# A change to a kernel

A Trainium2 kernel in raw Bass. Each change is traced through the code before it is run; then its result is given, and at the end why.

## The inputs

The reference program's inputs, by name, type and shape:

~~~text
x: float32 [16, 128, 256]
ctx_2048: float32 [16, 128, 256]
mask_BxS2_bk0: bool [16, 128]
L0_attn_ln_g: float32 [256]
L0_attn_ln_b: float32 [256]
L0_attn_Wq: float32 [256, 256]
L0_attn_bq: float32 [256]
L0_attn_Wk: float32 [256, 256]
L0_attn_bk: float32 [256]
L0_attn_Wv: float32 [256, 256]
L0_attn_bv: float32 [256]
L0_attn_Wo: float32 [256, 256]
L0_attn_bo: float32 [256]
L0_xattn_norm_w: float32 [256]
L0_xattn_wq: float32 [256, 256]
L0_xattn_wk: float32 [256, 256]
L0_xattn_wv: float32 [256, 256]
L0_xattn_wo: float32 [256, 256]
L0_xattn_wg: float32 [256, 256]
L0_ffn_gate_w: float32 [8, 256]
L0_ffn_wd: float32 [8, 64, 256]
L0_ffn_bd: float32 [8, 64]
L0_ffn_wu: float32 [8, 256, 64]
L0_ffn_bu: float32 [8, 256]
L0_ffn_ws_d: float32 [64, 256]
L0_ffn_bs_d: float32 [64]
L0_ffn_ws_u: float32 [256, 64]
L0_ffn_bs_u: float32 [256]
~~~

## The kernel

This version passes the check below. Parts that the changes do not touch are left out, as marked.

~~~python
import concourse.bass as bass
from concourse import mybir
from contextlib import ExitStack
F32 = mybir.dt.float32
BF16 = mybir.dt.bfloat16
U8 = mybir.dt.uint8
ALU = mybir.AluOpType
ACT = mybir.ActivationFunctionType
AX = mybir.AxisListType
NB = 16
P = 128
D = 256
KC = D // P
NH = 16
DH = D // NH
NR = 4
NE = 8
BD = 64
EC = NE * BD // P
SCALE = DH ** -0.5
BIG = -1.0e30
EPS_LN = 1e-5
EPS_RMS = 1e-6
def decoder_layer(nc, x, ctx_in, mask, cols_in, rows_in, wa_in, wo_a_in, wb_in, wdn_in, wup_in, wsu_in,
                  bsd_in, out):
    es = ExitStack()
    with es:
        def sb(name, shape, dt=F32):
            return es.enter_context(nc.sbuf_tensor(name, shape, dt))
        def sem(name):
            return es.enter_context(nc.semaphore(name))
        identf = sb("identf", [P, P])
        identb = sb("identb", [P, P], BF16)
        ones = sb("ones", [P, P])
        onesb = sb("onesb", [P, P], BF16)
        neg_half = sb("neg_half", [P, 2])
        causal = sb("causal", [P, P], BF16)
        head_row = sb("head_row", [P, NH, P], BF16)
        parity = sb("parity", [P, 2])
        expert_row = sb("expert_row", [P, EC, P], BF16)
        wa = sb("wa", [P, KC, 3, D])
        wo_a = sb("wo_a", [P, KC, D])
        wb = sb("wb", [P, KC, 5, D])
# ... lines 44 to 47 left out
        g_col, b_col, nw_col = (vecs[:, i * KC:(i + 1) * KC] for i in range(3))
# ... lines 49 to 54 left out
        row_bc = sb("row_bc", [P, 2, D])
        mask_u8 = sb("mask_u8", [NB, P], U8)
        mask_f = sb("mask_f", [NB, P])
        valid = sb("valid", [P, NB])
        none_valid = sb("none_valid", [P, NB])
        key_cols = sb("key_cols", [P, NB, 3])
        x_in = [sb(f"x_in{i}", [P, D]) for i in range(2)]
        c_in = [sb(f"c_in{i}", [P, D]) for i in range(2)]
        x_bo = [sb(f"x_bo{i}", [P, D]) for i in range(2)]
        xn = sb("xn", [P, D])
        t1 = sb("t1", [P, 2, KC, P])
        t2 = sb("t2", [P, 2, KC, P])
        q_a, q_b = (sb(n, [P, KC, 2, P]) for n in ("q_a", "q_b"))
        k_a, k_b = (sb(n, [P, KC, P]) for n in ("k_a", "k_b"))
        v_a = sb("v_a", [P, 8, 3, DH])
        v_b = [sb(f"v_b{i}", [P, 8, 3, DH]) for i in range(2)]
        den_a = sb("den_a", [P, 3, DH])
        den_b = [sb(f"den_b{i}", [P, 3, DH]) for i in range(2)]
        cols = [sb(f"cols{i}", [P, 3]) for i in range(2)]
        mdiag = [sb(f"mdiag{i}", [P, P], BF16) for i in range(2)]
        nm_a, nm_b = (sb(n, [P, NH], BF16) for n in ("nm_a", "nm_b"))
        nmt_a, nmt_b = (sb(n, [P, P], BF16) for n in ("nmt_a", "nmt_b"))
        e_a, e_b = (sb(n, [P, NR, 2, 2, P]) for n in ("e_a", "e_b"))
# ... lines 78 to 104 left out
        S = es.enter_context(nc.psum_tensor("S", [P, NR, 2, 2, P], F32))
        G = [es.enter_context(nc.psum_tensor(f"G{i}", [P, 512], F32)) for i in range(4)]
        m_in, vec_in, wa_ld, wv_ld, wo_ld, wb_ld, wc_ld = (
            sem(n) for n in "m_in vec_in wa_ld wv_ld wo_ld wb_ld wc_ld".split())
        x_ld = [sem(f"x_ld{i}") for i in range(2)]
        c_ld = [sem(f"c_ld{i}") for i in range(2)]
        out_st = [sem(f"out_st{i}") for i in range(2)]
        k_pool, k_fill, k_dve, k_pe, k_ready = (sem(n) for n in "k_pool k_fill k_dve k_pe k_ready".split())
        (xn_ve, xn_rs, xn_ok, xbo_ok, t1_mm, t1_sb, qa_mm, ka_mm, qa_sb, ka_sb, v_mm, v_sb, sma_mm, nma_ok,
         mta_mm, mta_sb, sta_mm, ea_ok, em_ok, sa_mm, oa_mm, oa_sb, woa_mm, ya_ok, vea_ok, rsa_ok,
         xr_ok) = (sem(n) for n in (
             "xn_ve xn_rs xn_ok xbo_ok t1_mm t1_sb qa_mm ka_mm qa_sb ka_sb v_mm v_sb sma_mm nma_ok "
             "mta_mm mta_sb sta_mm ea_ok em_ok sa_mm oa_mm oa_sb woa_mm ya_ok vea_ok rsa_ok "
             "xr_ok").split())
        (col_ok, bm_ok, tx_mm, tx_sb, kb_mm, kb_sb, qb_mm, qb_sb, gb_mm, gate_ok, smb_mm, nmb_ok, mtb_mm, mtb_sb,
         stb_mm, eb_ok, sb_mm, ob_mm, ob_sb, wob_mm, zb_ok, veb_ok, rsb_ok, x2_ok, x2b_ok) = (
             sem(n) for n in (
                 "col_ok bm_ok tx_mm tx_sb kb_mm kb_sb qb_mm qb_sb gb_mm gate_ok smb_mm nmb_ok mtb_mm mtb_sb "
                 "stb_mm eb_ok sb_mm ob_mm ob_sb wob_mm zb_ok veb_ok rsb_ok x2_ok x2b_ok").split())
        (ty_mm, ty_sb, dn2_mm, lgt_sb, dn1_mm, lt_mm, lg_ok, gap_ok, rth_ok, comb_ok, ct_mm, ct_sb,
         h_ok, ce_mm, hc_ok, up_mm, yc_ok, vec_ok, rsc_ok, out_ok) = (sem(n) for n in (
             "ty_mm ty_sb dn2_mm lgt_sb dn1_mm lt_mm lg_ok gap_ok rth_ok comb_ok ct_mm ct_sb "
             "h_ok ce_mm hc_ok up_mm yc_ok vec_ok rsc_ok out_ok").split())
        def wait(eng, signal, n):
            if isinstance(n, int):
                n = min(n, NB)
                if n <= 0:
                    return
            eng.wait_ge(signal, n)
        def schedule(eng, step):
            for s in (0, 1):
                step(s, s % 2)
            with eng.Fori(2, NB - 3, 2) as i:
                step(i, 0)
                step(i + 1, 1)
            for s in range(NB - 2, NB + 2):
                step(s, s % 2)
        def live(s, lag):
            return not isinstance(s, int) or 0 <= s - lag < NB
        block = es.enter_context(nc.Block())
        @block.sync
        def _(sp):
            def load_x(b, p):
                sp.dma_start(x_in[p][:, :], x[bass.ds(b, 1), :, :].rearrange("a t d -> (a t) d")).then_inc(x_ld[p], 16)
            def load_c(b, p):
                sp.dma_start(c_in[p][:, :], ctx_in[bass.ds(b, 1), :, :].rearrange("a t d -> (a t) d")).then_inc(c_ld[p], 16)
            load_x(0, 0)
            sp.dma_start(vecs[:, :], cols_in).then_inc(vec_in, 16)
            sp.dma_start(wa[:, :, 0:2, :], wa_in[:, :, 0:2, :]).then_inc(wa_ld, 16)
            sp.dma_start(wa[:, :, 2, :], wa_in[:, :, 2, :]).then_inc(wv_ld, 16)
            load_c(0, 0)
            load_x(1, 1)
            sp.dma_start(wb[:, :, :, :], wb_in).then_inc(wb_ld, 16)
            def step(s, p):
                if not isinstance(s, int) or s + 2 < NB:
                    wait(sp, xn_ok, s + 1)
                    wait(sp, xbo_ok, s + 1)
                    load_x(s + 2, p)
                if not isinstance(s, int) or s + 1 < NB:
                    sp.wait_ge(t1_mm, s + 1)
                    load_c(s + 1, 1 - p)
                if live(s, 2):
                    wait(sp, out_ok, s - 1)
                    sp.dma_start(out[bass.ds(s - 2, 1), :, :].rearrange("a t d -> (a t) d"),
                                 o_out[p][:, :]).then_inc(out_st[p], 16)
            schedule(sp, step)
            for p in range(2):
                sp.wait_ge(out_st[p], 16 * NB // 2)
        @block.gpsimd
        def _(pool):
            gp = nc.gpsimd
            gp.memset(identf[:, :], 0.0)
            gp.memset(identb[:, :], 0.0).then_inc(k_pool, 1)
            pool.wait_ge(k_pool, 1)
            gp.affine_select(out=identf[:, :], in_=identf[:, :], compare_op=ALU.not_equal, fill=1.0,
# ... lines 180 to 199 left out
            def rstd(ve, rs, ve_ok, rs_ok, n):
                wait(pool, ve_ok, n)
                gp.tensor_tensor(rs[:, :], ve[:, :], neg_half[:, 0:rs.shape[1]], ALU.pow).then_inc(rs_ok, 1)
            def residual(n, p):
                wait(pool, ya_ok, n - 2)
                gp.tensor_tensor(x_bo[p][:, :], x_in[p][:, :], row_bc[:, 0, :], ALU.add).then_inc(xbo_ok, 1)
# ... lines 206 to 208 left out
            def step(s, p):
                if live(s + 1, 0):
                    rstd(ve_x, rs_x, xn_ve, xn_rs, s + 2)
                if isinstance(s, int) and s == 0:
                    pool.wait_ge(k_ready, 1)
                    residual(1, 0)
                if live(s + 1, 0):
                    residual(s + 2, 1 - p)
                if live(s, 0):
                    wait(pool, ob_mm, s - 1)
                    gp.tensor_copy(cols[p][:, :], key_cols[:, bass.ds(s, 1), :].rearrange("p a c -> p (a c)")).then_inc(col_ok, 1)
                    wait(pool, col_ok, s + 1)
                    gp.tensor_tensor(mdiag[p][:, :], identb[:, :], cols[p][:, 2:3].to_broadcast([P, P]), ALU.mult)
                if live(s, 2):
                    rstd(ve_b, rs_b, veb_ok, rsb_ok, s - 1)
                    wait(pool, x2_ok, s - 1)
                    wait(pool, yc_ok, s - 2)
                    gp.tensor_tensor(x2_b[:, :], x2[:, :], row_bc[:, 1, :], ALU.add).then_inc(x2b_ok, 1)
                if live(s, 0):
                    wait(pool, ea_ok, s + 1)
                    gp.tensor_tensor(den_b[p][:, 0::2, :], den_a[:, 0::2, :],
                                     cols[p][:, 1:2].unsqueeze(1).to_broadcast([P, 2, DH]), ALU.mult).then_inc(bm_ok, 1)
                    gp.affine_select(out=e_a[:, :, :, :, :].rearrange("p r c a q -> p (r c a) q"),
                                     in_=e_a[:, :, :, :, :].rearrange("p r c a q -> p (r c a) q"),
# ... lines 233 to 240 left out
        def _(act):
            ac = nc.scalar
            act.dma_start(mask_u8[:, :], mask).then_inc(m_in, 16)
            act.dma_start(rows[:, :, :], rows_in).then_inc(wo_ld, 16)
            act.dma_start(wo_a[:, :, :], wo_a_in).then_inc(wo_ld, 16)
# ... lines 246 to 248 left out
            act.dma_start(wup[:, :, :], wup_in).then_inc(wc_ld, 16)
            act.wait_ge(k_fill, 1)
            ac.activation(warm[:, :], neg_half[:, 0:1], ACT.Exp)
            act.wait_ge(vec_in, 16)
            def first_t(s):
                act.wait_ge(t1_mm, s + 1)
                if live(s, 0):
                    for k in range(KC):
                        last = ac.activation(t1[:, 0, k, :], G[2][:, k * P:(k + 1) * P], ACT.Identity,
                                             scale=g_col[:, k:k + 1], bias=b_col[:, k:k + 1])
                if live(s, 1):
                    last = ac.activation(t1[:, 1, :, :].rearrange("p k t -> p (k t)"), G[2][:, 256:512], ACT.Copy)
                last.then_inc(t1_sb, 1)
            def keys_a(n):
                wait(act, ka_mm, n)
                for c in range(KC):
                    last = ac.activation(k_a[:, c, :], G[1][:, c * P:(c + 1) * P], ACT.Identity,
                                         bias=bk_col[:, c:c + 1])
                last.then_inc(ka_sb, 1)
            first_t(0)
            keys_a(1)
            def step(s, p):
                A, B, B2 = live(s, 0), live(s, 1), live(s, 2)
                def turned_maxima_b():
                    wait(act, mtb_mm, s)
                    ac.activation(nmt_b[0:NH, :], S[0:NH, 0, 0, 0, 0:64].bitcast(BF16), ACT.Copy).then_inc(mtb_sb, 1)
                if isinstance(s, int) and s == 1:
# ... lines 276 to 288 left out
                if B:
                    wait(act, tx_mm, s)
                    wait(act, gb_mm, s - 1)
                    for k in range(KC):
                        last = ac.activation(t2[:, 0, k, :], G[2][:, k * P:(k + 1) * P], ACT.Copy,
                                             scale=nw_col[:, k:k + 1])
                    last.then_inc(tx_sb, 1)
                    wait(act, kb_mm, s)
                    ac.activation(k_b[:, :, :].rearrange("p c t -> p (c t)"), G[0][:, 0:256], ACT.Copy).then_inc(kb_sb, 1)
                if A:
                    wait(act, mta_mm, s + 1)
                    ac.activation(nmt_a[0:NH, :], S[0:NH, 0, 0, 0, 0:64].bitcast(BF16), ACT.Copy).then_inc(mta_sb, 1)
                if live(s + 1, 0) or live(s + 1, 1):
                    first_t(s + 1)
                if B2:
                    wait(act, ty_mm, s - 1)
                    ac.activation(t2[:, 1, :, :].rearrange("p k t -> p (k t)"), G[1][:, 0:256], ACT.Copy).then_inc(ty_sb, 1)
                if B:
                    wait(act, gb_mm, s)
                    wait(act, zb_ok, s - 1)
                    ac.activation(gate[:, :], G[3][:, 0:256], ACT.Tanh, scale=0.5).then_inc(gate_ok, 1)
                if B2:
                    wait(act, dn2_mm, s - 1)
                    ac.activation(lg_t[BD:BD + NE, :], G[1][BD:BD + NE, 0:P], ACT.Copy).then_inc(lgt_sb, 1)
                    ac.activation(hs[0:BD, :], G[1][0:BD, 0:P], ACT.Gelu, bias=bsd_col[:, :])
                    wait(act, gap_ok, s - 1)
                    ac.activation(rth[:, :], gap[:, :], ACT.Tanh, scale=0.5).then_inc(rth_ok, 1)
                    if B and not A:
                        turned_maxima_b()
# ... lines 318 to 331 left out
                if B:
                    wait(act, stb_mm, s)
                    ac.activation(e_b[:, :, :, :, :].rearrange("p r c a q -> p (r c a q)"),
                                  S[:, :, :, :, :].rearrange("p r c a q -> p (r c a q)"), ACT.Exp,
                                  scale=SCALE, bias=cols[1 - p][:, 2:3]).then_inc(eb_ok, 1)
            schedule(act, step)
        @block.vector
        def _(dve):
            v = nc.vector
            def set_up():
                for k in range(KC):
                    v.tensor_scalar(bq_par[:, k, :], parity[:, :], bq_col[:, k:k + 1], None, ALU.mult)
                    v.tensor_scalar(bvb[:, k, :], ones[:, :], bv_col[:, k:k + 1], None, ALU.mult)
                dve.wait_ge(m_in, 16)
                v.tensor_copy(mask_f[:, :], mask_u8[:, :]).then_inc(k_dve, 1)
                dve.wait_ge(k_pe, 1)
                v.tensor_copy(valid[:, :], G[0][:, 0:NB]).then_inc(k_dve, 1)
                dve.drain()
                v.tensor_copy(key_cols[:, :, 0], valid[:, :])
                queries_a(1)
            def set_up_rows():
                dve.wait_ge(k_pe, 2)
                v.tensor_scalar(none_valid[:, :], G[1][:, 0:NB], 0.5, None, ALU.is_lt)
                dve.drain()
                v.tensor_tensor(key_cols[:, :, 1], none_valid[:, :], valid[:, :], ALU.max)
                dve.drain()
                v.tensor_scalar(key_cols[:, :, 2], key_cols[:, :, 1], -BIG, BIG, ALU.mult, ALU.add)
                v.tensor_copy(row_bc[:, :, :].rearrange("p a n -> p (a n)"), G[3][:, :]).then_inc(k_ready, 1)
            def stats(y, st, mv, ve, ve_ok, rms=False):
                v.bn_stats(st[:, :], y)
                dve.drain()
                v.bn_aggr(mv[:, :], st[:, :])
                dve.drain()
                last = v.tensor_scalar(ve[:, 0:1], mv[:, 1:2], EPS_LN, None, ALU.add)
                if rms:
                    last = v.tensor_scalar(ve[:, 1:2], mv[:, 1:2], 1.0 + EPS_RMS, EPS_RMS * EPS_LN, ALU.mult, ALU.add)
                last.then_inc(ve_ok, 1)
            def first_norm(n, p, loaded):
                dve.wait_ge(x_ld[p], loaded)
                stats(x_in[p][:, :], st_x, mv_x, ve_x, xn_ve)
                wait(dve, xn_rs, n)
                if not isinstance(n, int) or n > 1:
                    dve.wait_ge(t1_mm, n - 1)
                v.tensor_scalar(xn[:, :], x_in[p][:, :], mv_x[:, 0:1], rs_x[:, :], ALU.subtract, ALU.mult).then_inc(xn_ok, 1)
            def queries_a(n):
                wait(dve, qa_mm, n)
                wait(dve, sta_mm, n - 1)
                for c in range(KC):
                    for a in range(2):
                        last = v.tensor_scalar(q_a[:, c, a, :], G[3][:, c * P:(c + 1) * P], parity[:, a:a + 1],
                                               bq_par[:, c, a:a + 1], ALU.mult, ALU.add)
                last.then_inc(qa_sb, 1)
            for tile, value in ((neg_half, -0.5), (ones, 1.0), (onesb, 1.0),
                                (comb3_t, 0.0), (hs, 0.0), (nmt_a, 0.0), (nmt_b, 0.0)):
                v.memset(tile[:, :], value)
            for tile, value in ((v_a, 0.0), (v_b[0], 0.0), (v_b[1], 0.0)):
# ... lines 388 to 390 left out
            dve.drain()
            v.memset(den_a[:, 1:2, :], 0.0).then_inc(k_fill, 1)
            dve.wait_ge(k_pool, 2)
            v.reduce_sum(parity[:, :], identf[:, :].rearrange("p (r a d) -> p a r d", a=2, d=DH), axis=AX.XY)
            first_norm(1, 0, 16)
            dve.wait_ge(vec_in, 16)
            set_up()
            def router(n):
                wait(dve, lt_mm, n)
                v.tensor_copy(lg[:, :], G[2][:, 0:NE]).then_inc(lg_ok, 1)
                dve.drain()
                v.max(top8[:, :], lg[:, :])
                largest, second = top8[:, 0:1], top8[:, 1:2]
                dve.drain()
                v.tensor_tensor(gap[:, :], largest, second, ALU.subtract).then_inc(gap_ok, 1)
                v.tensor_scalar(is_second[:, :], lg[:, :], second, None, ALU.is_equal)
                v.tensor_tensor(above[:, :], largest, second, ALU.is_gt)
                v.tensor_scalar(is_largest[:, :], lg[:, :], largest, 2.0, ALU.is_equal, ALU.mult)
                dve.drain()
                v.tensor_tensor_scan(count[:, :], ones[:, 0:NE], is_second[:, :], above[:, :], ALU.mult, ALU.add)
                dve.drain()
                v.scalar_tensor_tensor(out=taken[:, :], in0=count[:, :], scalar=2.0, in1=is_second[:, :],
                                       op0=ALU.is_le, op1=ALU.mult)
                dve.drain()
                v.scalar_tensor_tensor(out=chosen[:, :], in0=lg[:, :], scalar=second, in1=taken[:, :],
                                       op0=ALU.is_gt, op1=ALU.add)
                dve.drain()
                v.scalar_tensor_tensor(out=side[:, :], in0=is_largest[:, :], scalar=1.0, in1=chosen[:, :],
                                       op0=ALU.subtract, op1=ALU.mult)
                dve.drain()
                wait(dve, rth_ok, n)
                for dst in (comb[:, :], comb3[:, 0, :]):
                    v.scalar_tensor_tensor(out=dst, in0=side[:, :], scalar=rth[:, :], in1=chosen[:, :],
                                           op0=ALU.mult, op1=ALU.add)
                dve.drain()
                v.tensor_tensor(crest[:, :], comb[:, :], comb3[:, 0, :], ALU.subtract)
                dve.drain()
                v.tensor_copy(comb3[:, 1, :], crest[:, :])
                dve.drain()
                v.tensor_tensor(comb3[:, 2, :], crest[:, :], comb3[:, 1, :], ALU.subtract).then_inc(comb_ok, 1)
            def step(s, p):
                A, B, B2 = live(s, 0), live(s, 1), live(s, 2)
                def add_c(n):
                    wait(dve, up_mm, n)
                    wait(dve, x2b_ok, n)
                    v.tensor_tensor(y_c[:, :], G[2][:, 0:256], x2_b[:, :], ALU.add).then_inc(yc_ok, 1)
                    dve.drain()
                    stats(y_c[:, :], st_c, mv_c, ve_c, vec_ok)
                def norm_c(n, p):
                    wait(dve, rsc_ok, n)
                    if not isinstance(n, int) or n >= 3:
                        dve.wait_ge(out_st[p], 8 * n - 8 - 8 * p)
                    v.tensor_scalar(o_out[p][:, :], y_c[:, :], mv_c[:, 0:1], rs_c[:, :], ALU.subtract, ALU.mult).then_inc(out_ok, 1)
                def queries_b():
                    wait(dve, qb_mm, s)
                    for a in range(2):
                        last = v.tensor_scalar(q_b[:, :, a, :], G[3][:, 0:256].rearrange("p (c t) -> p c t", c=KC),
                                               parity[:, a:a + 1], None, ALU.mult)
                    last.then_inc(qb_sb, 1)
                def maxima_b():
                    wait(dve, smb_mm, s)
                    v.tensor_reduce(nm_b[:, :], S[:, :, :, :, :].rearrange("p r c a k -> p (r c a) k"),
                                    op=ALU.max, axis=AX.X, negate=True).then_inc(nmb_ok, 1)
# ... lines 454 to 469 left out
                if B2:
                    wait(dve, wob_mm, s - 1)
                    v.scalar_tensor_tensor(out=z_b[:, :], in0=gate[:, :], scalar=1.0, in1=G[1][:, 0:256],
                                           op0=ALU.add, op1=ALU.mult).then_inc(zb_ok, 1)
                    if B and not A:
                        queries_b()
# ... lines 476 to 481 left out
                    queries_b()
                if B2 and not B:
                    norm_c(s - 2, 1 - p)
                if B2:
                    wait(dve, rsb_ok, s - 1)
                    wait(dve, x2b_ok, s - 2)
                    v.tensor_scalar(x2[:, :], y_b[:, :], mv_b[:, 0:1], rs_b[:, :], ALU.subtract, ALU.mult).then_inc(x2_ok, 1)
                if B and not A:
                    maxima_b()
                if B2:
                    router(s - 1)
                    wait(dve, ct_mm, s - 1)
                    v.tensor_copy(comb3_t[0:3 * NE, :], G[2][0:3 * NE, 0:64].bitcast(BF16))
                    v.tensor_scalar(hs[BD:BD + NE, :], G[2][0:NE, 64:192], 0.5, None, ALU.mult).then_inc(ct_sb, 1)
                if live(s + 1, 0):
                    queries_a(s + 2)
# ... lines 498 to 513 left out
                if A:
                    wait(dve, woa_mm, s + 1)
                    wait(dve, xbo_ok, s + 1)
                    v.tensor_tensor(y_a[:, :], G[1][:, 0:256], x_bo[p][:, :], ALU.add).then_inc(ya_ok, 1)
                    dve.drain()
                    stats(y_a[:, :], st_a, mv_a, ve_a, vea_ok, rms=True)
                    wait(dve, rsa_ok, s + 1)
                    v.tensor_scalar(xr[:, :], y_a[:, :], mv_a[:, 0:1], rs_a[:, 1:2], ALU.subtract, ALU.mult).then_inc(xr_ok, 1)
                    v.tensor_scalar(x1[p][:, :], y_a[:, :], mv_a[:, 0:1], rs_a[:, 0:1], ALU.subtract, ALU.mult)
            schedule(dve, step)
        @block.tensor
        def _(pe):
            mm = nc.tensor.matmul
            def project_t(dst, w, i, src, a):
                for m in range(KC):
                    for k in range(KC):
                        last = mm(dst[:, m * P:(m + 1) * P], w[:, k, i, m * P:(m + 1) * P], src[:, a, k, :],
                                  start=(k == 0), stop=(k == KC - 1))
                return last
            def project(dst, src, w, i):
                for k in range(KC):
                    last = mm(dst, src[:, k, :], w[:, k, i, :], start=(k == 0), stop=(k == KC - 1))
                return last
            def high(t):
                return t.bitcast(BF16)
            def scores_for_max(q, k, mask_l, mask_r):
                for r in range(NR):
                    mm(S[:, r, :, :, :].rearrange("p c a k -> p (c a) k"), mask_l,
                       mask_r.unsqueeze(1).to_broadcast([P, 4, P]), start=True, stop=False, skip_group_check=True)
                for c in range(KC):
                    for a in range(2):
                        for r in range(NR):
                            g = slice(32 * r, 32 * r + 32)
                            last = mm(S[:, r, c, a, :], high(q[g, c, a, :])[:, 1::2], high(k[g, c, :])[:, 1::2],
                                      start=False, stop=True, skip_group_check=True)
                return last
            def scores_t(q, k, nmt, c):
                for r in range(NR):
                    for a in range(2):
                        mm(S[:, r, c, a, :], head_row[:, 4 * r + 2 * c + a, :], nmt[:, :],
                           start=(c == 0 and a == 0), stop=False, skip_group_check=True)
                for r in range(NR):
                    g = slice(32 * r, 32 * r + 32)
                    last = mm(S[:, r, c, :, :], k[g, c, :], q[g, c, :, :], start=False, stop=True,
                              skip_group_check=True)
                return last
            def values(dst, v_, e):
                for c in range(KC):
                    for a in range(2):
                        for r in range(NR):
                            last = mm(dst[32 * r:32 * r + 32, c * P:(c + 1) * P],
                                      v_[:, 4 * c + r, a:a + 2, :].rearrange("p a d -> p (a d)"), e[:, r, c, a, :],
                                      start=(a == 0), stop=(a == 1))
                return last
            def sums(dst, e, den):
                for a in range(2):
                    for r in range(NR):
                        last = mm(dst[32 * r:32 * r + 32, 0:256].rearrange("p (c q) -> p c q", c=KC),
                                  den[:, a:a + 2, :].rearrange("p a d -> p (a d)"), e[:, r, :, a, :],
                                  start=(a == 0), stop=(a == 1))
                return last
            def turn(dst, src):
                for k in range(KC):
                    last = nc.tensor.transpose(dst[:, k * P:(k + 1) * P], src[:, k * P:(k + 1) * P], identf[:, :])
                return last
            def first_t(s, p):
                if live(s, 0):
                    wait(pe, xn_ok, s + 1)
                    last = turn(G[2][:, 0:256], xn)
                if live(s, 1):
                    pe.wait_ge(c_ld[1 - p], 8 * (s - 1) + 16 - 8 * (1 - p))
                    last = turn(G[2][:, 256:512], c_in[1 - p])
                last.then_inc(t1_mm, 1)
            def query_a(s):
                pe.wait_ge(t1_sb, s + 1)
                project_t(G[3][:, 0:256], wa, 0, t1, 0).then_inc(qa_mm, 1)
            def key_a(s):
                project_t(G[1][:, 0:256], wa, 1, t1, 0).then_inc(ka_mm, 1)
            pe.wait_ge(k_pool, 2)
            first_t(0, 0)
            pe.wait_ge(k_dve, 1)
            nc.tensor.transpose(G[0][:, 0:NB], mask_f[:, :], identf[0:NB, 0:NB]).then_inc(k_pe, 1)
            pe.wait_ge(wa_ld, 16)
            query_a(0)
            key_a(0)
            def set_up_rows():
                pe.wait_ge(k_dve, 2)
                pe.wait_ge(ka_sb, 1)
                mm(G[1][:, 0:NB], ones[:, :], valid[:, :], start=True, stop=True)
                pe.wait_ge(wo_ld, 32)
                mm(G[3][:, 0:D], ones[0:1, :], rows[:, 0, :], start=True, stop=False)
                for k in range(KC):
                    mm(G[3][:, 0:D], bvb[:, k, :], wo_a[:, k, :], start=False, stop=(k == KC - 1))
                mm(G[3][:, D:2 * D], ones[0:1, :], rows[:, 1, :], start=True, stop=True).then_inc(k_pe, 1)
            def step(s, p):
                A, B, B2 = live(s, 0), live(s, 1), live(s, 2)
                if isinstance(s, int) and s == 0:
                    pe.wait_ge(wv_ld, 16)
                    pe.wait_ge(k_dve, 2)
                    pe.wait_ge(k_pool, 6)
                if isinstance(s, int) and s == 1:
                    pe.wait_ge(wb_ld, 16)
                    pe.wait_ge(wc_ld, 64)
                def maxima_b():
                    wait(pe, qb_sb, s)
                    wait(pe, kb_sb, s)
                    wait(pe, ea_ok, s + 1)
                    wait(pe, bm_ok, s)
                    scores_for_max(q_b, k_b, onesb[:, :], mdiag[1 - p][:, :]).then_inc(smb_mm, 1)
                def up(n, part):
                    if part == 0:
                        wait(pe, ct_sb, n)
                        mm(G[2][:, 0:256], hs[:, :], wsu[:, :], start=True, stop=False)
                        return
                    wait(pe, hc_ok, n)
                    for j in range(EC):
                        last = mm(G[2][:, 0:256], hc[:, j, :], wup[:, j, :], start=False, stop=(j == EC - 1))
                    last.then_inc(up_mm, 1)
                def turn_maxima_b():
                    wait(pe, nmb_ok, s)
                    nc.tensor.transpose(S[0:NH, 0, 0, 0, 0:64].bitcast(BF16), nm_b[:, :], identb[:, :]).then_inc(mtb_mm, 1)
                if A or B:
                    pe.wait_ge(t1_sb, s + 1)
                    wait(pe, oa_sb, s)
                if A:
                    last = project(G[0][:, 0:256], t1[:, 0, :, :], wa, 2)
                if B:
                    last = project(G[0][:, 256:512], t1[:, 1, :, :], wb, 3)
                if A or B:
                    last.then_inc(v_mm, 1)
                if A and not B2:
                    wait(pe, qa_sb, s + 1)
                    wait(pe, ka_sb, s + 1)
                    wait(pe, ea_ok, s)
                    scores_for_max(q_a, k_a, identb[:, :], causal[:, :]).then_inc(sma_mm, 1)
                if isinstance(s, int) and s == 0:
                    set_up_rows()
                if B:
                    wait(pe, yc_ok, s - 2)
                    wait(pe, xr_ok, s)
                    turn(G[2][:, 0:256], xr).then_inc(tx_mm, 1)
                if B2:
                    wait(pe, eb_ok, s - 1)
# ... lines 657 to 663 left out
                if A and B2:
                    wait(pe, qa_sb, s + 1)
                    wait(pe, ka_sb, s + 1)
                    wait(pe, eb_ok, s - 1)
                    scores_for_max(q_a, k_a, identb[:, :], causal[:, :]).then_inc(sma_mm, 1)
                if B:
                    pe.wait_ge(v_sb, s + 1)
                    project_t(G[0][:, 0:256], wb, 2, t1, 1).then_inc(kb_mm, 1)
                if B2:
                    wait(pe, ob_sb, s - 1)
                    project(G[1][:, 0:256], o_b, wb, 4).then_inc(wob_mm, 1)
                if B:
                    wait(pe, tx_sb, s)
                    wait(pe, ob_sb, s - 1)
                    wait(pe, oa_sb, s)
                    project_t(G[3][:, 0:256], wb, 0, t2, 0).then_inc(qb_mm, 1)
                if A:
                    wait(pe, nma_ok, s + 1)
                    nc.tensor.transpose(S[0:NH, 0, 0, 0, 0:64].bitcast(BF16), nm_a[:, :], identb[:, :]).then_inc(mta_mm, 1)
                if live(s + 1, 0) or live(s + 1, 1):
                    wait(pe, tx_sb, s)
                    first_t(s + 1, 1 - p)
                if A:
                    wait(pe, mta_sb, s + 1)
                    scores_t(q_a, k_a, nmt_a, 0)
                if B and not A:
                    maxima_b()
                if B2:
                    wait(pe, x2_ok, s - 1)
                    wait(pe, zb_ok, s - 1)
                    turn(G[1][:, 0:256], x2).then_inc(ty_mm, 1)
                if B:
                    wait(pe, qb_sb, s)
                    project(G[3][:, 0:256], t2[:, 0, :, :], wb, 1).then_inc(gb_mm, 1)
                if B2:
                    wait(pe, ty_sb, s - 1)
                    for k in range(KC):
                        last = mm(G[1][0:BD + NE, 0:P], wdn[:, k, NE * BD:], t2[:, 1, k, :], start=(k == 0), stop=(k == KC - 1))
                    last.then_inc(dn2_mm, 1)
                    wait(pe, kb_sb, s)
                    for j in range(EC):
                        if j == (2 if A else 1):
                            wait(pe, lgt_sb, s - 1)
                            pe.wait_ge(t1_sb, min(s + 2, NB + 1) if isinstance(s, int) else s + 2)
                            wait(pe, tx_sb, s)
                            mm(G[2][:, 0:NE], lg_t[BD:BD + NE, :], identf[BD:BD + NE, BD:BD + NE],
                               start=True, stop=True).then_inc(lt_mm, 1)
                        for k in range(KC):
                            last = mm(G[0][:, j * P:(j + 1) * P], wdn[:, k, j * P:(j + 1) * P], t2[:, 1, k, :],
                                      start=(k == 0), stop=(k == KC - 1))
                    last.then_inc(dn1_mm, 1)
                if A:
                    scores_t(q_a, k_a, nmt_a, 1).then_inc(sta_mm, 1)
                if live(s + 1, 0):
                    wait(pe, gate_ok, s)
                    if isinstance(s, int) and s == 0:
                        pe.wait_ge(k_ready, 1)
# ... lines 721 to 771 left out
_OUT = ((NB, P, D), "float32")
def kernel(x, ctx_2048, mask_BxS2_bk0, L0_attn_ln_g, L0_attn_ln_b, L0_attn_Wq, L0_attn_bq, L0_attn_Wk,
# ... lines 774 to 779 left out
    A = np.asarray
    def k_rows(*ws):
        w = np.concatenate(ws, axis=1)
        return w.reshape(-1, P, w.shape[1]).transpose(1, 0, 2)
    def columns(*vs):
        return np.concatenate([A(v).reshape(-1, P) for v in vs]).T
    wd, wu = A(L0_ffn_wd), A(L0_ffn_wu)
    laid_out = [
        ("x", A(x)), ("ctx", A(ctx_2048)), ("mask", A(mask_BxS2_bk0)),
        ("vectors", columns(L0_attn_ln_g, L0_attn_ln_b, L0_xattn_norm_w, L0_attn_bq, L0_attn_bk, L0_attn_bv,
                            L0_ffn_bd)),
        ("rows", np.stack([A(L0_attn_bo), A(L0_ffn_bs_u)])[None]),
# ... lines 792 to 802 left out
    for name, a in laid_out:
        a = np.ascontiguousarray(a)
        arrays[f"in_{name}"] = a
        args.append(nc.dram_tensor(f"in_{name}", a.shape, mybir.dt.from_np(a.dtype), kind="ExternalInput").ap())
    out = nc.dram_tensor("out", _OUT[0], mybir.dt.from_np(np.dtype(_OUT[1])), kind="ExternalOutput").ap()
# ... lines 808 to 811 left out
~~~

## The check

Each version is built for the chip and then run in the instruction-level simulator with its race detector on. The run must end, and the outputs must be finite and agree with the reference within bounds. A version can fail by a data race, a semaphore race, a deadlock, NaN or inf, wrong values, a read of memory that it has not written, or a refusal by the build. The simulator fills memory that was never written with NaN and refuses most reads of bytes that still belong to an earlier tile. The race detector takes semaphore waits and drains, with what follows from them, as order. Queue order serves between TensorE's matmuls and transposes, except in the row-tile case below; on another engine it does not order a compute instruction's write after an earlier compute instruction's read, whatever the distance. It also counts as data races, when nothing orders them, two engines on one PSUM bank and 32-partition quadrant, reads included; two matmuls from different row tiles of one tiling mode into one bank and quadrant; and two Pool instructions in which different Q7 cores both read or both write the same 16 partitions, the cores being counted from each operand's start partition. A wait on an engine's compute instruction covers its earlier compute instructions. Most reads of SBUF or PSUM bytes last written under another tensor's name are refused, padding included.

## Change 1, to the kernel above

~~~diff
--- before.py
+++ after.py
@@ -32,11 +32,11 @@
         identf = sb("identf", [P, P])
         identb = sb("identb", [P, P], BF16)
         ones = sb("ones", [P, P])
-        onesb = sb("onesb", [P, P], BF16)
         neg_half = sb("neg_half", [P, 2])
         causal = sb("causal", [P, P], BF16)
         head_row = sb("head_row", [P, NH, P], BF16)
         parity = sb("parity", [P, 2])
+        other = sb("other", [P, 2])
         expert_row = sb("expert_row", [P, EC, P], BF16)
         wa = sb("wa", [P, KC, 3, D])
         wo_a = sb("wo_a", [P, KC, D])
@@ -55,14 +55,17 @@
         row_bc = sb("row_bc", [P, 2, D])
         mask_u8 = sb("mask_u8", [NB, P], U8)
         mask_f = sb("mask_f", [NB, P])
+        mask_g = sb("mask_g", [NB, P])
+        mask_any = sb("mask_any", [NB, 2])
+        mask_add = sb("mask_add", [P, P], BF16)
         valid = sb("valid", [P, NB])
         none_valid = sb("none_valid", [P, NB])
         key_cols = sb("key_cols", [P, NB, 3])
         x_in = [sb(f"x_in{i}", [P, D]) for i in range(2)]
-        c_in = [sb(f"c_in{i}", [P, D]) for i in range(2)]
+        c_t = [sb(f"c_t{i}", [P, KC, P]) for i in range(2)]
         x_bo = [sb(f"x_bo{i}", [P, D]) for i in range(2)]
         xn = sb("xn", [P, D])
-        t1 = sb("t1", [P, 2, KC, P])
+        t1 = sb("t1", [P, KC, P])
         t2 = sb("t2", [P, 2, KC, P])
         q_a, q_b = (sb(n, [P, KC, 2, P]) for n in ("q_a", "q_b"))
         k_a, k_b = (sb(n, [P, KC, P]) for n in ("k_a", "k_b"))
@@ -71,7 +74,9 @@
         den_a = sb("den_a", [P, 3, DH])
         den_b = [sb(f"den_b{i}", [P, 3, DH]) for i in range(2)]
         cols = [sb(f"cols{i}", [P, 3]) for i in range(2)]
-        mdiag = [sb(f"mdiag{i}", [P, P], BF16) for i in range(2)]
+        mask_t = sb("mask_t", [P, 2, P])
+        q_m = sb("q_m", [P, 2, KC, P], BF16)
+        k_m = sb("k_m", [P, 2, KC, P], BF16)
         nm_a, nm_b = (sb(n, [P, NH], BF16) for n in ("nm_a", "nm_b"))
         nmt_a, nmt_b = (sb(n, [P, P], BF16) for n in ("nmt_a", "nmt_b"))
         e_a, e_b = (sb(n, [P, NR, 2, 2, P]) for n in ("e_a", "e_b"))
@@ -109,17 +114,17 @@
         x_ld = [sem(f"x_ld{i}") for i in range(2)]
         c_ld = [sem(f"c_ld{i}") for i in range(2)]
         out_st = [sem(f"out_st{i}") for i in range(2)]
-        k_pool, k_fill, k_dve, k_pe, k_ready = (sem(n) for n in "k_pool k_fill k_dve k_pe k_ready".split())
+        k_pool, k_fill, k_dve, k_mask, k_pe, k_ready = (sem(n) for n in "k_pool k_fill k_dve k_mask k_pe k_ready".split())
         (xn_ve, xn_rs, xn_ok, xbo_ok, t1_mm, t1_sb, qa_mm, ka_mm, qa_sb, ka_sb, v_mm, v_sb, sma_mm, nma_ok,
          mta_mm, mta_sb, sta_mm, ea_ok, em_ok, sa_mm, oa_mm, oa_sb, woa_mm, ya_ok, vea_ok, rsa_ok,
          xr_ok) = (sem(n) for n in (
              "xn_ve xn_rs xn_ok xbo_ok t1_mm t1_sb qa_mm ka_mm qa_sb ka_sb v_mm v_sb sma_mm nma_ok "
              "mta_mm mta_sb sta_mm ea_ok em_ok sa_mm oa_mm oa_sb woa_mm ya_ok vea_ok rsa_ok "
              "xr_ok").split())
-        (col_ok, bm_ok, tx_mm, tx_sb, kb_mm, kb_sb, qb_mm, qb_sb, gb_mm, gate_ok, smb_mm, nmb_ok, mtb_mm, mtb_sb,
+        (col_ok, bm_ok, mk_mm, mk_sb, km_ok, qm_ok, tx_mm, tx_sb, kb_mm, kb_sb, qb_mm, qb_sb, gb_mm, gate_ok, smb_mm, nmb_ok, mtb_mm, mtb_sb,
          stb_mm, eb_ok, sb_mm, ob_mm, ob_sb, wob_mm, zb_ok, veb_ok, rsb_ok, x2_ok, x2b_ok) = (
              sem(n) for n in (
-                 "col_ok bm_ok tx_mm tx_sb kb_mm kb_sb qb_mm qb_sb gb_mm gate_ok smb_mm nmb_ok mtb_mm mtb_sb "
+                 "col_ok bm_ok mk_mm mk_sb km_ok qm_ok tx_mm tx_sb kb_mm kb_sb qb_mm qb_sb gb_mm gate_ok smb_mm nmb_ok mtb_mm mtb_sb "
                  "stb_mm eb_ok sb_mm ob_mm ob_sb wob_mm zb_ok veb_ok rsb_ok x2_ok x2b_ok").split())
         (ty_mm, ty_sb, dn2_mm, lgt_sb, dn1_mm, lt_mm, lg_ok, gap_ok, rth_ok, comb_ok, ct_mm, ct_sb,
          h_ok, ce_mm, hc_ok, up_mm, yc_ok, vec_ok, rsc_ok, out_ok) = (sem(n) for n in (
@@ -147,7 +152,7 @@
             def load_x(b, p):
                 sp.dma_start(x_in[p][:, :], x[bass.ds(b, 1), :, :].rearrange("a t d -> (a t) d")).then_inc(x_ld[p], 16)
             def load_c(b, p):
-                sp.dma_start(c_in[p][:, :], ctx_in[bass.ds(b, 1), :, :].rearrange("a t d -> (a t) d")).then_inc(c_ld[p], 16)
+                sp.dma_start(c_t[p][:, :, :], ctx_in[bass.ds(b, 1), :, :, :].rearrange("a p k t -> (a p) k t")).then_inc(c_ld[p], 16)
             load_x(0, 0)
             sp.dma_start(vecs[:, :], cols_in).then_inc(vec_in, 16)
             sp.dma_start(wa[:, :, 0:2, :], wa_in[:, :, 0:2, :]).then_inc(wa_ld, 16)
@@ -161,7 +166,7 @@
                     wait(sp, xbo_ok, s + 1)
                     load_x(s + 2, p)
                 if not isinstance(s, int) or s + 1 < NB:
-                    sp.wait_ge(t1_mm, s + 1)
+                    wait(sp, kb_mm, s)
                     load_c(s + 1, 1 - p)
                 if live(s, 2):
                     wait(sp, out_ok, s - 1)
@@ -217,14 +222,13 @@
                 if live(s, 0):
                     wait(pool, ob_mm, s - 1)
                     gp.tensor_copy(cols[p][:, :], key_cols[:, bass.ds(s, 1), :].rearrange("p a c -> p (a c)")).then_inc(col_ok, 1)
-                    wait(pool, col_ok, s + 1)
-                    gp.tensor_tensor(mdiag[p][:, :], identb[:, :], cols[p][:, 2:3].to_broadcast([P, P]), ALU.mult)
                 if live(s, 2):
                     rstd(ve_b, rs_b, veb_ok, rsb_ok, s - 1)
                     wait(pool, x2_ok, s - 1)
                     wait(pool, yc_ok, s - 2)
                     gp.tensor_tensor(x2_b[:, :], x2[:, :], row_bc[:, 1, :], ALU.add).then_inc(x2b_ok, 1)
                 if live(s, 0):
+                    wait(pool, col_ok, s + 1)
                     wait(pool, ea_ok, s + 1)
                     gp.tensor_tensor(den_b[p][:, 0::2, :], den_a[:, 0::2, :],
                                      cols[p][:, 1:2].unsqueeze(1).to_broadcast([P, 2, DH]), ALU.mult).then_inc(bm_ok, 1)
@@ -251,13 +255,10 @@
             ac.activation(warm[:, :], neg_half[:, 0:1], ACT.Exp)
             act.wait_ge(vec_in, 16)
             def first_t(s):
-                act.wait_ge(t1_mm, s + 1)
-                if live(s, 0):
-                    for k in range(KC):
-                        last = ac.activation(t1[:, 0, k, :], G[2][:, k * P:(k + 1) * P], ACT.Identity,
-                                             scale=g_col[:, k:k + 1], bias=b_col[:, k:k + 1])
-                if live(s, 1):
-                    last = ac.activation(t1[:, 1, :, :].rearrange("p k t -> p (k t)"), G[2][:, 256:512], ACT.Copy)
+                wait(act, t1_mm, s + 1)
+                for k in range(KC):
+                    last = ac.activation(t1[:, k, :], G[2][:, k * P:(k + 1) * P], ACT.Identity,
+                                         scale=g_col[:, k:k + 1], bias=b_col[:, k:k + 1])
                 last.then_inc(t1_sb, 1)
             def keys_a(n):
                 wait(act, ka_mm, n)
@@ -298,8 +299,19 @@
                 if A:
                     wait(act, mta_mm, s + 1)
                     ac.activation(nmt_a[0:NH, :], S[0:NH, 0, 0, 0, 0:64].bitcast(BF16), ACT.Copy).then_inc(mta_sb, 1)
-                if live(s + 1, 0) or live(s + 1, 1):
+                if live(s + 1, 0):
                     first_t(s + 1)
+                if A:
+                    wait(act, mk_mm, s + 1)
+                    wait(act, km_ok, s)
+                    for a in range(2):
+                        last = ac.activation(mask_t[:, a, :], G[2][:, 256:256 + P], ACT.Copy, scale=other[:, a:a + 1])
+                    last.then_inc(mk_sb, 1)
+                if B:
+                    wait(act, qb_sb, s)
+                    for a in range(2):
+                        last = ac.activation(q_m[:, a, :, :], q_b[:, :, a, :], ACT.Identity, bias=other[:, a:a + 1])
+                    last.then_inc(qm_ok, 1)
                 if B2:
                     wait(act, ty_mm, s - 1)
                     ac.activation(t2[:, 1, :, :].rearrange("p k t -> p (k t)"), G[1][:, 0:256], ACT.Copy).then_inc(ty_sb, 1)
@@ -344,6 +356,14 @@
                     v.tensor_scalar(bvb[:, k, :], ones[:, :], bv_col[:, k:k + 1], None, ALU.mult)
                 dve.wait_ge(m_in, 16)
                 v.tensor_copy(mask_f[:, :], mask_u8[:, :]).then_inc(k_dve, 1)
+                dve.drain()
+                v.reduce_max(mask_any[:, 0:1], mask_f[:, :], axis=AX.X)
+                dve.drain()
+                v.tensor_scalar(mask_any[:, 1:2], mask_any[:, 0:1], -1.0, 1.0, ALU.mult, ALU.add)
+                dve.drain()
+                v.tensor_scalar(mask_g[:, :], mask_f[:, :], mask_any[:, 1:2], None, ALU.max)
+                dve.drain()
+                v.tensor_scalar(mask_add[0:NB, :], mask_g[:, :], -BIG, BIG, ALU.mult, ALU.add).then_inc(k_mask, 1)
                 dve.wait_ge(k_pe, 1)
                 v.tensor_copy(valid[:, :], G[0][:, 0:NB]).then_inc(k_dve, 1)
                 dve.drain()
@@ -381,7 +401,7 @@
                         last = v.tensor_scalar(q_a[:, c, a, :], G[3][:, c * P:(c + 1) * P], parity[:, a:a + 1],
                                                bq_par[:, c, a:a + 1], ALU.mult, ALU.add)
                 last.then_inc(qa_sb, 1)
-            for tile, value in ((neg_half, -0.5), (ones, 1.0), (onesb, 1.0),
+            for tile, value in ((neg_half, -0.5), (ones, 1.0), (mask_add, 0.0),
                                 (comb3_t, 0.0), (hs, 0.0), (nmt_a, 0.0), (nmt_b, 0.0)):
                 v.memset(tile[:, :], value)
             for tile, value in ((v_a, 0.0), (v_b[0], 0.0), (v_b[1], 0.0)):
@@ -393,6 +413,7 @@
             dve.wait_ge(k_pool, 2)
             v.reduce_sum(parity[:, :], identf[:, :].rearrange("p (r a d) -> p a r d", a=2, d=DH), axis=AX.XY)
             first_norm(1, 0, 16)
+            v.tensor_scalar(other[:, :], parity[:, :], -1.0, 1.0, ALU.mult, ALU.add)
             dve.wait_ge(vec_in, 16)
             set_up()
             def router(n):
@@ -482,6 +503,14 @@
                     queries_b()
                 if B2 and not B:
                     norm_c(s - 2, 1 - p)
+                if B:
+                    wait(dve, kb_sb, s)
+                    wait(dve, mk_sb, s)
+                    for a in range(2):
+                        last = v.scalar_tensor_tensor(out=k_m[:, a, :, :], in0=k_b[:, :, :], scalar=parity[:, a:a + 1],
+                                                      in1=mask_t[:, a, :].unsqueeze(1).to_broadcast([P, KC, P]),
+                                                      op0=ALU.mult, op1=ALU.add)
+                    last.then_inc(km_ok, 1)
                 if B2:
                     wait(dve, rsb_ok, s - 1)
                     wait(dve, x2b_ok, s - 2)
@@ -524,10 +553,10 @@
         @block.tensor
         def _(pe):
             mm = nc.tensor.matmul
-            def project_t(dst, w, i, src, a):
+            def project_t(dst, w, i, src):
                 for m in range(KC):
                     for k in range(KC):
-                        last = mm(dst[:, m * P:(m + 1) * P], w[:, k, i, m * P:(m + 1) * P], src[:, a, k, :],
+                        last = mm(dst[:, m * P:(m + 1) * P], w[:, k, i, m * P:(m + 1) * P], src[:, k, :],
                                   start=(k == 0), stop=(k == KC - 1))
                 return last
             def project(dst, src, w, i):
@@ -536,17 +565,19 @@
                 return last
             def high(t):
                 return t.bitcast(BF16)
-            def scores_for_max(q, k, mask_l, mask_r):
+            def products(pairs, start):
+                for c, a, q, k in pairs:
+                    for r in range(NR):
+                        g = slice(32 * r, 32 * r + 32)
+                        last = mm(S[:, r, c, a, :], q[g, :], k[g, :], start=(start and c == 0 and a == 0),
+                                  stop=True, skip_group_check=True)
+                return last
+            def scores_for_max_a():
                 for r in range(NR):
-                    mm(S[:, r, :, :, :].rearrange("p c a k -> p (c a) k"), mask_l,
-                       mask_r.unsqueeze(1).to_broadcast([P, 4, P]), start=True, stop=False, skip_group_check=True)
-                for c in range(KC):
-                    for a in range(2):
-                        for r in range(NR):
-                            g = slice(32 * r, 32 * r + 32)
-                            last = mm(S[:, r, c, a, :], high(q[g, c, a, :])[:, 1::2], high(k[g, c, :])[:, 1::2],
-                                      start=False, stop=True, skip_group_check=True)
-                return last
+                    mm(S[:, r, :, :, :].rearrange("p c a k -> p (c a) k"), identb[:, :],
+                       causal[:, :].unsqueeze(1).to_broadcast([P, 4, P]), start=True, stop=False, skip_group_check=True)
+                return products([(c, a, high(q_a[:, c, a, :])[:, 1::2], high(k_a[:, c, :])[:, 1::2])
+                                 for c in range(KC) for a in range(2)], False)
             def scores_t(q, k, nmt, c):
                 for r in range(NR):
                     for a in range(2):
@@ -576,21 +607,16 @@
                 for k in range(KC):
                     last = nc.tensor.transpose(dst[:, k * P:(k + 1) * P], src[:, k * P:(k + 1) * P], identf[:, :])
                 return last
-            def first_t(s, p):
-                if live(s, 0):
-                    wait(pe, xn_ok, s + 1)
-                    last = turn(G[2][:, 0:256], xn)
-                if live(s, 1):
-                    pe.wait_ge(c_ld[1 - p], 8 * (s - 1) + 16 - 8 * (1 - p))
-                    last = turn(G[2][:, 256:512], c_in[1 - p])
-                last.then_inc(t1_mm, 1)
+            def first_t(s):
+                wait(pe, xn_ok, s + 1)
+                turn(G[2][:, 0:256], xn).then_inc(t1_mm, 1)
             def query_a(s):
                 pe.wait_ge(t1_sb, s + 1)
-                project_t(G[3][:, 0:256], wa, 0, t1, 0).then_inc(qa_mm, 1)
+                project_t(G[3][:, 0:256], wa, 0, t1).then_inc(qa_mm, 1)
             def key_a(s):
-                project_t(G[1][:, 0:256], wa, 1, t1, 0).then_inc(ka_mm, 1)
+                project_t(G[1][:, 0:256], wa, 1, t1).then_inc(ka_mm, 1)
             pe.wait_ge(k_pool, 2)
-            first_t(0, 0)
+            first_t(0)
             pe.wait_ge(k_dve, 1)
             nc.tensor.transpose(G[0][:, 0:NB], mask_f[:, :], identf[0:NB, 0:NB]).then_inc(k_pe, 1)
             pe.wait_ge(wa_ld, 16)
@@ -615,11 +641,11 @@
                     pe.wait_ge(wb_ld, 16)
                     pe.wait_ge(wc_ld, 64)
                 def maxima_b():
-                    wait(pe, qb_sb, s)
-                    wait(pe, kb_sb, s)
+                    wait(pe, qm_ok, s)
+                    wait(pe, km_ok, s)
                     wait(pe, ea_ok, s + 1)
-                    wait(pe, bm_ok, s)
-                    scores_for_max(q_b, k_b, onesb[:, :], mdiag[1 - p][:, :]).then_inc(smb_mm, 1)
+                    products([(c, a, q_m[:, a, c, :], k_m[:, a, c, :]) for c in range(KC) for a in range(2)],
+                             True).then_inc(smb_mm, 1)
                 def up(n, part):
                     if part == 0:
                         wait(pe, ct_sb, n)
@@ -632,20 +658,22 @@
                 def turn_maxima_b():
                     wait(pe, nmb_ok, s)
                     nc.tensor.transpose(S[0:NH, 0, 0, 0, 0:64].bitcast(BF16), nm_b[:, :], identb[:, :]).then_inc(mtb_mm, 1)
+                if A:
+                    wait(pe, t1_sb, s + 1)
                 if A or B:
-                    pe.wait_ge(t1_sb, s + 1)
                     wait(pe, oa_sb, s)
                 if A:
-                    last = project(G[0][:, 0:256], t1[:, 0, :, :], wa, 2)
-                if B:
-                    last = project(G[0][:, 256:512], t1[:, 1, :, :], wb, 3)
+                    last = project(G[0][:, 0:256], t1, wa, 2)
+                if B:
+                    pe.wait_ge(c_ld[1 - p], 8 * (s - 1) + 16 - 8 * (1 - p))
+                    last = project(G[0][:, 256:512], c_t[1 - p], wb, 3)
                 if A or B:
                     last.then_inc(v_mm, 1)
                 if A and not B2:
                     wait(pe, qa_sb, s + 1)
                     wait(pe, ka_sb, s + 1)
                     wait(pe, ea_ok, s)
-                    scores_for_max(q_a, k_a, identb[:, :], causal[:, :]).then_inc(sma_mm, 1)
+                    scores_for_max_a().then_inc(sma_mm, 1)
                 if isinstance(s, int) and s == 0:
                     set_up_rows()
                 if B:
@@ -665,10 +693,10 @@
                     wait(pe, qa_sb, s + 1)
                     wait(pe, ka_sb, s + 1)
                     wait(pe, eb_ok, s - 1)
-                    scores_for_max(q_a, k_a, identb[:, :], causal[:, :]).then_inc(sma_mm, 1)
+                    scores_for_max_a().then_inc(sma_mm, 1)
                 if B:
                     pe.wait_ge(v_sb, s + 1)
-                    project_t(G[0][:, 0:256], wb, 2, t1, 1).then_inc(kb_mm, 1)
+                    project_t(G[0][:, 0:256], wb, 2, c_t[1 - p]).then_inc(kb_mm, 1)
                 if B2:
                     wait(pe, ob_sb, s - 1)
                     project(G[1][:, 0:256], o_b, wb, 4).then_inc(wob_mm, 1)
@@ -676,13 +704,18 @@
                     wait(pe, tx_sb, s)
                     wait(pe, ob_sb, s - 1)
                     wait(pe, oa_sb, s)
-                    project_t(G[3][:, 0:256], wb, 0, t2, 0).then_inc(qb_mm, 1)
+                    project_t(G[3][:, 0:256], wb, 0, t2[:, 0, :, :]).then_inc(qb_mm, 1)
                 if A:
                     wait(pe, nma_ok, s + 1)
                     nc.tensor.transpose(S[0:NH, 0, 0, 0, 0:64].bitcast(BF16), nm_a[:, :], identb[:, :]).then_inc(mta_mm, 1)
-                if live(s + 1, 0) or live(s + 1, 1):
-                    wait(pe, tx_sb, s)
-                    first_t(s + 1, 1 - p)
+                wait(pe, tx_sb, s)
+                if live(s + 1, 0):
+                    first_t(s + 1)
+                if A:
+                    if isinstance(s, int) and s == 0:
+                        pe.wait_ge(k_mask, 1)
+                    mm(G[2][:, 256:256 + P], head_row[:, bass.ds(s, 1), :].rearrange("p a t -> p (a t)"), mask_add[:, :],
+                       start=True, stop=True).then_inc(mk_mm, 1)
                 if A:
                     wait(pe, mta_sb, s + 1)
                     scores_t(q_a, k_a, nmt_a, 0)
@@ -704,7 +737,8 @@
                     for j in range(EC):
                         if j == (2 if A else 1):
                             wait(pe, lgt_sb, s - 1)
-                            pe.wait_ge(t1_sb, min(s + 2, NB + 1) if isinstance(s, int) else s + 2)
+                            wait(pe, t1_sb, s + 2)
+                            wait(pe, mk_sb, s + 1)
                             wait(pe, tx_sb, s)
                             mm(G[2][:, 0:NE], lg_t[BD:BD + NE, :], identf[BD:BD + NE, BD:BD + NE],
                                start=True, stop=True).then_inc(lt_mm, 1)
@@ -785,7 +819,7 @@
         return np.concatenate([A(v).reshape(-1, P) for v in vs]).T
     wd, wu = A(L0_ffn_wd), A(L0_ffn_wu)
     laid_out = [
-        ("x", A(x)), ("ctx", A(ctx_2048)), ("mask", A(mask_BxS2_bk0)),
+        ("x", A(x)), ("ctx", A(ctx_2048).reshape(NB, P, KC, P).transpose(0, 3, 2, 1)), ("mask", A(mask_BxS2_bk0)),
         ("vectors", columns(L0_attn_ln_g, L0_attn_ln_b, L0_xattn_norm_w, L0_attn_bq, L0_attn_bk, L0_attn_bv,
                             L0_ffn_bd)),
         ("rows", np.stack([A(L0_attn_bo), A(L0_ffn_bs_u)])[None]),
~~~

### Trace

1. The hunks, in order.
   - Tiles: `onesb` and `mdiag` go. `other`, `mask_g`, `mask_any`, `mask_add` (BF16), `mask_t`, `q_m` and `k_m` (BF16) are new. `c_in` becomes `c_t` [P, KC, P], and `t1` loses its axis of two.
   - Semaphores `k_mask`, `mk_mm`, `mk_sb`, `km_ok` and `qm_ok` are new.
   - SP: `load_c` fills `c_t` and waits `kb_mm` >= s instead of `t1_mm`.
   - Pool: the `mdiag` product goes and the `col_ok` wait moves down.
   - ACT: `first_t` has only the x half. New blocks write `mask_t` from `G[2][:, 256:384]` and `q_m` from `q_b`.
   - DVE: the mask chain in `set_up`, `other`, and the `k_m` block are new.
   - PE: `products` and `scores_for_max_a` are new. `maxima_b` waits `qm_ok`, `km_ok` and `ea_ok`, and no longer `bm_ok`. `first_t` has no context half. The value and key projections read `c_t`. A matmul into `G[2][:, 256:384]` follows `first_t(s + 1)`. The `lt` matmul also waits `mk_sb`.
   - Host: ctx is pre-transposed.

2. Context layout. The host array is [NB, P(d), KC, P(t)], and `"a p k t -> (a p) k t"` gives [128, 2, 128], the shape of `c_t[p]`. `project` takes `src[:, k, :]` as stationary with contraction over d, and `project_t` takes it as moving. Both match the former `t1[:, 1, k, :]`.

3. Context timing. PE at s=1, p=1 waits `c_ld[0]` >= 0+16-0 = 16. At s=2, p=0 it waits `c_ld[1]` >= 8+16-8 = 16. At s=3 it waits `c_ld[0]` >= 16+16 = 32. Is a refill early? SP at step s loads slot 1-p after `kb_mm` >= s. That increment comes from PE's last read of batch s-1, which sat in slot 1-p, and the value projection precedes it on PE. At s=0 the wait is empty and slot 1 is new. The refill closes.

4. Mask algebra. `mask_any[:, 1:2]` is 1 for a row with no valid key, so `mask_g` is all ones there, and `mask_add` is 0 or -1e30. Rows 16 to 127 of `mask_add` are zero from the memset. `mask_add` is a legal moving operand with 128 columns. `head_row[:, s, :]` selects row s, going by its use with `nmt`; its set-up is left out. NH = NB = 16 keeps index s inside. `other` is 1-`parity`. In each 32-row group `q_m` holds q on its own 16 rows and 1 on the others, while `k_m` holds k and the mask. The masked sum is about -1.6e31, which is finite in fp32 and bf16. Values close.

5. First writers. `other` is written by DVE from `parity` after `first_norm`, which contains drains. ACT first reads it after `mk_mm` >= 1, and PE issued that matmul after `k_mask` >= 1, which DVE raises later than `other`. This closes. The `set_up` chain has a drain between each dependent pair.

6. The removed `bm_ok` wait: can `sums` on `den_b`, or the e_b Exp bias `cols[1 - p]`, now be early? Pool writes both before its `affine_select` of `e_a`. The increment and the wait on that select fall in left-out lines, and `em_ok` is the semaphore named for it. If PE waits for it before consuming batch s-1's `e_a`, it covers the earlier Pool instructions. No fault is shown in the printed lines.

7. Bank use in `products`. `S[:, r]` is 4*128*4 = 2048 bytes, one bank. Row tile r writes only bank r. With start only at c=0, a=0, the first matmul clears the bank's bits. The Trainium skill's PSUM page says a matmul without the flag overwrites where the bit is clear, so the other three column ranges overwrite. While A is live, the prior reader, the e_a Exp, is awaited by `ea_ok` s+1; at s=16 it is the e_b Exp, awaited by `eb_ok` s-1. This closes.

8. `k_m`, `q_m` and `mask_t` reuse. Are they overwritten early?
   - `mask_t` for batch s is written after `km_ok` >= s, so DVE has finished reading batch s-1's.
   - `k_m` for batch s-1 is written at DVE step s. Its former PE reader raised `smb_mm` s-1, and DVE itself awaited that for the previous maxima in `maxima_b`.
   - `q_m` on ACT follows an earlier `stb_mm` wait of the previous step, which lies after those products on PE.
   All three close.

9. Is there a cycle through `km_ok`? At s=5, ACT publishes `kb_sb` 5, serves `first_t(6)`, then waits `mk_mm` 6 and `km_ok` 5. DVE's k_m block needs `kb_sb` 5 and `mk_sb` 5, the latter from ACT step 4. PE's `mk_mm` 6 needs nothing from this block. The printed waits show no cycle. At s=0 the `km_ok` wait is empty.

10. The new matmul into G[2]. G[2] is [P, 512] fp32, exactly one 2 KiB bank. PE's lines run:
    `first_t(s + 1)`, whose `turn(G[2][:, 0:256], xn).then_inc(t1_mm, 1)` makes `t1_mm` = s+2;
    at s=0 only, `pe.wait_ge(k_mask, 1)`;
    `mm(G[2][:, 256:256 + P], ...).then_inc(mk_mm, 1)`.
    Between the transposes and this matmul there is no wait on ACT.

11. ACT's side. `first_t(s + 1)` does `wait(act, t1_mm, s + 2)`, then two activations reading `G[2][:, 0:128]` and `G[2][:, 128:256]`, then raises `t1_sb`. Only after them does ACT `wait(act, mk_mm, s + 1)`. Does anything order the reads against the matmul?
    - Reads after the matmul would need `mk_mm` s+1 before them. The waits printed just before are `mta_mm` s+1 and `t1_mm` s+2, both raised by PE ahead of the matmul.
    - The matmul after the reads would need `t1_sb` s+2 on PE. PE's next such wait is before the `lt` matmul, or at s=0 and s=1 in `query_a(s + 1)`, both later than this matmul.
    - `k_mask` comes from DVE's `set_up` and says nothing of ACT.

12. Numbers. At s=0, `t1_mm` reaches 2, ACT starts reading columns 0:256, and PE writes columns 256:384 over all 128 partitions. At s=5, `t1_mm` reaches 7 and the same pair is free. At s=15, `live(16, 0)` is false, so no `first_t` pair exists and that trip is clean. Trips 0 to 14 all have the pair.

13. Do disjoint columns save it? The Trainium skill's PSUM page states that a TensorE write and a ScalarE read on one bank and quadrant collide even at disjoint columns, and that semaphores must guard by bank. The former code put both transposes ahead of one `t1_mm`, so ACT read only after both. The new matmul falls after the increment and lost that order.

14. Remaining G[2] uses. The `lt` matmul awaits `t1_sb` s+2, `mk_sb` s+1 and `tx_sb` s. At step 1 the `xr` turn follows `xr_ok` 1, which descends from `ea_ok` 1; ACT raises that after the mask reads of step 0, as far as the left-out placement shows. These do not change the finding.

15. Weighing. The unordered PE write against the ACT reads of bank G[2] exists from step 0, on every schedule, in fully printed lines. No deadlock, bad value or illegal operand appears ahead of it. The forecast is a PSUM bank conflict, reported as a data race.

Verdict before the run: it fails with a data race (chance of passing: 4 in 100).

### Result

The version failed with a data race.

~~~text
PsumBankConflict: PSUM bank conflict (core 0): Activation READ(G2) and the earlier PE WRITE(G2) both use PSUM bank 6, partitions 0-31, and nothing orders them: the earlier instruction is PE instruction #42 and engine Activation is only synchronized with PE instructions through #41.
Prior Instruction I-1401 :  PE Matmult wait:S[k_mask]>=1 out=[dt.float32@G2_set+256:[[512, 128], [1, 128]]] in=[dt.bfloat16@mask_add_set:[[128, 128], [1, 128]], dt.bfloat16@head_row_set:[[2048, 128], [1, 128]]] start_tensor_calc=True stop_tensor_calc=True tile_size=(128, 128) tile_position=(0, 0)  update:S[mk_mm]++1
Current Instruction I-325 : ACT Activation wait:S[t1_mm]>=2 out=[dt.float32@t1_set:[[256, 128], [1, 128]]] in=[dt.float32@G2_set:[[512, 128], [1, 128]], dt.float32@vecs_set+2:[[16, 128], [1, 1]], dt.float32@vecs_set:[[16, 128], [1, 1]], 0] func=ActivationFunctionType.Identity 
~~~

## Trying a fix

Step 11 found this fault. I-1401 is the mask matmul into G2+256, PE instruction #42; I-325 is ACT's Identity read of G2, synchronized only through #41 by t1_mm>=2. Both use bank 6. Issuing the matmul before the transposes puts it under t1_mm.

~~~diff
--- before.py
+++ after.py
@@ -710,6 +710,4 @@
                     nc.tensor.transpose(S[0:NH, 0, 0, 0, 0:64].bitcast(BF16), nm_a[:, :], identb[:, :]).then_inc(mta_mm, 1)
                 wait(pe, tx_sb, s)
-                if live(s + 1, 0):
-                    first_t(s + 1)
                 if A:
                     if isinstance(s, int) and s == 0:
@@ -717,4 +715,6 @@
                     mm(G[2][:, 256:256 + P], head_row[:, bass.ds(s, 1), :].rearrange("p a t -> p (a t)"), mask_add[:, :],
                        start=True, stop=True).then_inc(mk_mm, 1)
+                if live(s + 1, 0):
+                    first_t(s + 1)
                 if A:
                     wait(pe, mta_sb, s + 1)
~~~

ACT's reads now wait for t1_mm s+2, which covers the mask matmul. Before it, tx_sb s clears the xr reads, and at s=0 t1_sb 1 clears the first. Later transposes clear bits, not the mask's data, and ACT reads the mask after them. No wait is added, and k_mask precedes k_dve 2, already awaited, so no new cycle arises. The remaining risk is a hidden fault in left-out lines, such as em_ok's cover for the removed bm_ok wait. Chance of passing: 83 in 100.

The patched version passed the check.

The pass confirms the order in the simulator; the patched version was not run on a chip. The patch cures the fault: only the matmul and `first_t(s + 1)` swap places, and the whole change stays. It gives up raising `t1_mm` ahead of the mask matmul, an overlap that one bank and quadrant forbids. The forecast's doubt about `em_ok` rested on left-out lines; the pass shows no race there. No other printed place needs mending.

## Why change 1 failed

The deciding rule is that two engines on one bank and quadrant need an order even at disjoint columns. It stands in the check's text and in the Trainium skill's PSUM page. By that page a chip is harmed too: if the accesses overlap, it raises `PSUM_COLLISION` and readers mostly get wrong data.

Before the change, both halves of `G[2]` were transposed ahead of a single `t1_mm` increment, so ACT's one wait covered both.

The trace in hindsight. The forecast was right, and by the real cause. Steps 10 to 13 decided it, and they hold. The message confirms step 12's s=0 trip; its s=5 value and its range of trips 0 to 14 recount correctly but were not run to a report. Step 6 rested on left-out lines for the dropped `bm_ok` wait, step 4 on the unseen set-up of `head_row`, and step 14 on left-out placement. The pass of the patched version settles those doubts, and steps 8 and 9 on reuse and cycles, for the simulator only, since the patch moves one matmul with its s=0 `k_mask` wait and neither adds nor drops a wait.

To carry over. When a matmul is added to a PSUM bank and quadrant that another engine reads, check that the semaphore releasing that reader is raised after the new matmul, or that the matmul waits for the reads. Disjoint columns of one bank and quadrant give no protection.
